# A change to a kernel

A Trainium2 kernel in raw Bass. Each change is traced through the code before it is run; then its result is given, and at the end why.

## The inputs

From the reference program:

~~~python
kernel_name = 'mk_conv_seq_d2_conv_nchw128_9ff37a'
~~~

The reference program's inputs, by name, type and shape:

~~~text
x: float32 [16, 128, 56, 56]
L0_conv_pos_w: float32 [128, 1, 3, 3]
L0_conv_pos_b: float32 [128]
L0_conv_ln1_g: float32 [128]
L0_conv_ln1_b: float32 [128]
L0_conv_qkv_w: float32 [128, 384]
L0_conv_qkv_b: float32 [384]
L0_conv_lepe_w: float32 [128, 1, 5, 5]
L0_conv_lepe_b: float32 [128]
L0_conv_wo_w: float32 [128, 128]
L0_conv_wo_b: float32 [128]
L0_conv_ln2_g: float32 [128]
L0_conv_ln2_b: float32 [128]
L0_conv_mlp_w1: float32 [128, 384]
L0_conv_mlp_b1: float32 [384]
L0_conv_mlp_w2: float32 [384, 128]
L0_conv_mlp_b2: float32 [128]
L1_conv_conv_w: float32 [128, 128, 3, 3]
L1_conv_conv_b: float32 [128]
L1_conv_gn_w: float32 [128]
L1_conv_gn_b: float32 [128]
L1_conv_in_proj_w: float32 [64, 16]
L1_conv_conv1d_w: float32 [32, 1, 4]
L1_conv_conv1d_b: float32 [32]
L1_conv_x_proj_w: float32 [33, 32]
L1_conv_dt_proj_w: float32 [32, 1]
L1_conv_dt_proj_b: float32 [32]
L1_conv_A_log: float32 [32, 16]
L1_conv_D: float32 [32]
L1_conv_out_proj_w: float32 [16, 32]
~~~

## The kernel

This version passes the check below. Parts that the changes do not touch are left out, as marked.

~~~python
from contextlib import ExitStack
import concourse.bass as bass
from concourse import mybir
FP32 = mybir.dt.float32
BF16 = mybir.dt.bfloat16
U32 = mybir.dt.uint32
ALU = mybir.AluOpType
ACT = mybir.ActivationFunctionType
AXX = mybir.AxisListType.X
IMGS, C, H, W = 16, 128, 56, 56
PIX = H * W
NWIN, WS = 7, 8
WPIX = WS * WS
P2 = NWIN * NWIN
STRIP = WS * W
# ... lines 16 to 19 left out
T, K, DI, NS, G = 8, 16, 32, 16, 4
# ... lines 21 to 23 left out
ONE = 1
TOK = T * C
HALF = NS // 2
NB = IMGS // G
EPS_LN, EPS_GN = 1e-6, 1e-5
_V = {}
def _columns():
    at = 0
# ... lines 32 to 38 left out
def layer0(nc, d, x3_dram, ys_dram):
    ctx = ExitStack()
    with ctx:
        def sb(name, shape, dt=FP32):
            return ctx.enter_context(nc.sbuf_tensor(name, shape, dt))
        sems = []
        def sem(name):
            sems.append(ctx.enter_context(nc.semaphore(name)))
            return sems[-1]
        bank = [ctx.enter_context(nc.psum_tensor(f"bank{i}", [C, 512], FP32)) for i in range(8)]
        vec = sb("vec", [C, NV])
        ident = sb("ident", [C, C])
# ... lines 51 to 89 left out
        VSLOTS = 4
# ... lines 91 to 93 left out
        on = sb("on", [C, 2, C])
        hid = sb("hid", [C, 2, MLP, STRIP])
        s_gate = sem("s_gate")
# ... lines 97 to 127 left out
        s_o = sem("s_o")
# ... lines 129 to 152 left out
        LQ = 3
        LROWS = H // (LQ + 1)
        LEPES = LEPE_TAPS * LQ
        LEAD, BODY = 5, 8
# ... lines 157 to 257 left out
        def _(act):
# ... lines 259 to 277 left out
            def window(b, w, par, i=None):
# ... lines 279 to 286 left out
                if i is None or i < NW:
# ... lines 288 to 291 left out
                    for hp in range(2):
                        nc.scalar.activation(prob[:, u, hp], bank[u][:, 256 * hp:256 * hp + 256], ACT.Exp,
                                             bias=nmax[:, u, hp:hp + 1], accum_out=psums[:, u, hp:hp + 1]
                                             ).then_inc(s_p, 1)
            with act.Fori(0, NB) as bq:
                with act.Fori(0, G) as bg:
# ... lines 298 to 310 left out
                    for j in range(2):
                        nc.scalar.activation(qw[:, j], bank[0][:, j * 64:j * 64 + P2], ACT.Identity,
                                             bias=fb[:, j:j + 1], scale=1.0 / WPIX).then_inc(s_qwe, 1)
                    for w in range(LEAD):
                        window(b, w, w % 2, w)
                    def tap_multiply(dy, dx):
# ... lines 317 to 319 left out
                        nc.scalar.activation(product(dx), vpad[:, bass.ds(dy + LQ * LROWS, LROWS), dx:dx + W], ACT.Copy,
                                             scale=vec[:, bass.ds(dy * 5 + dx + _V["lepe_w"][0], 1)]).then_inc(s_lm, 1)
# ... lines 322 to 337 left out
                    for s in range(SN):
                        for j in range(MLP):
# ... lines 340 to 342 left out
                            nc.scalar.activation(hid[:, s % 2, j], bank[3 + j][:, 0:STRIP], ACT.Gelu,
                                                 bias=fb[:, 3 + j:4 + j]).then_inc(s_g, 1)
# ... lines 345 to 349 left out
                    for s in range(SN):
                        act.wait_ge(s_cv, ONE + b * SN + s + 1)
                        p = bank[s % 2]
                        at = s * STRIP
                        lo, up = slice(0, 64), slice(64, 128)
                        n = STRIP if s < SN - 1 else STRIP - WPIX
                        nc.scalar.activation(ysb[lo, at:at + n], p[lo, 0:n], ACT.Identity, bias=v("conv_b", rows=lo))
                        if n < STRIP:
                            nc.scalar.activation(ysb[up, 0:WPIX], p[lo, n:STRIP], ACT.Identity,
                                                 bias=v("conv_b", rows=lo))
                        nc.scalar.activation(ysb[up, WPIX + at:WPIX + at + STRIP], p[up, 0:STRIP], ACT.Identity,
                                             bias=v("conv_b", rows=up)).then_inc(s_ys, 1)
# ... lines 362 to 366 left out
        def _(dve):
# ... lines 368 to 377 left out
            def lepe(b, dy, dx, part):
                src = vpad[:, bass.ds(dy + part * LROWS, LROWS), dx:dx + W]
                dst = oacc[:, part * LROWS:(part + 1) * LROWS, :]
# ... lines 381 to 419 left out
            with dve.Fori(0, NB) as bq:
                with dve.Fori(0, G) as bg:
# ... lines 422 to 486 left out
                    def residual(s):
                        dve.wait_ge(s_wo, ONE + b * SN + s + 1)
                        xs = x1[:, WS * s:WS * (s + 1), :].rearrange("c y x -> c (y x)")
                        nc.vector.scalar_tensor_tensor(out=xs, in0=bank[6 + s % 2][:, 0:STRIP], scalar=v("wo_b"),
                                                       in1=xs, op0=ALU.add, op1=ALU.add).then_inc(s_x2, 1)
# ... lines 492 to 500 left out
                    for s in range(SN):
# ... lines 502 to 504 left out
                        nc.vector.scalar_tensor_tensor(out=xs, in0=bank[6 + s % 2][:, 0:STRIP], scalar=v("mb2"),
                                                       in1=xs, op0=ALU.add, op1=ALU.add).then_inc(s_x3, 1)
        @block.tensor
        def _(pe):
# ... lines 509 to 518 left out
            with pe.Fori(0, NB) as bq:
                with pe.Fori(0, G) as bg:
# ... lines 521 to 572 left out
                    def window(w, par, slot, at, i=None):
# ... lines 574 to 591 left out
                        if i is None or 2 <= i <= NW + 1:
                            u = par
                            pe.wait_ge(s_pte, ONE + n - 1)
                            pe.wait_ge(s_vs[slot], ONE + 16 * TOPK * (b * len(range(slot, NW, VSLOTS)) + at))
                            if i is None or i >= 4:
                                pe.wait_ge(s_on, ONE + n - 3)
                            for hp in range(2):
                                for c in range(2):
                                    m = nc.tensor.matmul(bank[4 + u][:, 64 * hp:64 * hp + 64], pT[:, u, 2 * hp + c],
                                                         vsel[:, slot, c, 64 * hp:64 * hp + 64],
                                                         start=(c == 0), stop=(c == 1))
                            m.then_inc(s_o, 1)
                        if i is None or 1 <= i <= NW:
                            u = (par + 1) % 2
                            pe.wait_ge(s_p, ONE + 2 * n)
                            if i is None or i >= 3:
                                pe.wait_ge(s_pte, ONE + n - 2)
                            for hp in range(2):
                                for c in range(2):
                                    m = nc.tensor.transpose(bank[2 + u][:, C * (2 * hp + c):C * (2 * hp + c + 1)],
                                                            prob[:, u, hp, C * c:C * (c + 1)], ident[:, :])
# ... lines 613 to 615 left out
                    pe.sem_inc(s_gate, 1)
# ... lines 617 to 624 left out
                    def project(s):
                        if s >= 2:
                            pe.wait_ge(s_x2, ONE + b * SN + s - 1)
                        nc.tensor.matmul(bank[6 + s % 2][:, 0:STRIP], wo[:, :], strip_of(oacc, s),
                                         start=True, stop=False)
                        nc.tensor.matmul(bank[6 + s % 2][:, 0:STRIP], wo[:, :],
                                         att[:, NWIN * s:NWIN * (s + 1), :].rearrange("c w (y x) -> c y w x", y=WS),
                                         start=False, stop=True).then_inc(s_wo, 1)
# ... lines 633 to 635 left out
                    project(0)
                    project(1)
                    cen(0, 1)
                    for s in range(SN):
                        if s + 2 < SN:
                            project(s + 2)
# ... lines 642 to 663 left out
                    for s in range(SN):
# ... lines 665 to 667 left out
                        for k, (dy, dx) in enumerate(PTAPS):
# ... lines 669 to 672 left out
def sequences(nc, d, ys_dram, xr_dram):
    ctx = ExitStack()
    with ctx:
        def sb(name, shape, dt=FP32):
            return ctx.enter_context(nc.sbuf_tensor("b_" + name, shape, dt))
        sems = []
        def sem(name):
            sems.append(ctx.enter_context(nc.semaphore("b_" + name)))
            return sems[-1]
        acc = ctx.enter_context(nc.psum_tensor("b_acc", [C, TOK], FP32))
# ... lines 683 to 702 stand in the diff
        xc = sb("xc", [C, 2, T, C])
        zs = sb("zs", [C, 2, T, C])
        pre = sb("pre", [C, TOK])
# ... lines 706 to 712 stand in the diff
        bcs = sb("bcs", [3 * G * HALF, 2, 4, TOK], BF16)
# ... lines 714 to 724 stand in the diff
        s_yc = sem("yc")
        s_yr = sem("yr")
        s_t = sem("t")
        s_te = sem("te")
        s_x = sem("x")
        s_xe = sem("xe")
        s_z = sem("z")
        s_ze = sem("ze")
        s_d = sem("d")
        s_pre = sem("pre")
        s_el = sem("el")
# ... lines 736 to 746 stand in the diff
        s_st = sem("st")
        s_yd = sem("yd")
        s_y = sem("y")
        s_ym = sem("ym")
        s_o = sem("o")
        s_oe = sem("oe")
        s_os = sem("os")
        def v(name, i=0, n=1):
            at = _V[name][0] + i
            return vec[:, at:at + n]
# ... lines 757 to 777 stand in the diff
                for i in range(2):
# ... lines 779 to 788 stand in the diff
                             (wbc, "xp_bc"), (wout, "w_out"), (pickf, "pick")):
                sp.dma_start(dst[:, :], d[src]).then_inc(s_w, 16)
            sp.dma_start(wtap[:, :, :], d["taps"]).then_inc(s_w, 16)
# ... lines 792 to 798 stand in the diff
                                     ).then_inc(s_bcs, 16)
            def store(n):
                sp.wait_ge(s_oe, ONE + n + 1)
                sp.dma_start(xr_dram[bass.ds(n, 1)].rearrange("a c g p -> c (a g) p"), xo[:, :, :]).then_inc(s_os, 16)
            load(0)
            sp.wait_ge(s_yr, ONE + 1)
            load(1)
            split(0, 0)
            def body(n, par):
                if before_end(n, 2):
                    sp.wait_ge(s_yr, ONE + n + 2)
# ... lines 810 to 816 stand in the diff
            chunks(sp, body)
            store(NCH - 1)
# ... lines 819 to 862 stand in the diff
            act.preload_act_table_set("natural_log_exp_and_others")
# ... lines 864 to 923 stand in the diff
                        act.wait_ge(s_st, ONE + 2 * STEPS * n - 2 * STEPS + STEPS * (h + 1))
                for i in states:
                    nc.scalar.activation(dA[:, h, i, :], dt[:, C:TOK], ACT.Exp,
                                         scale=negA[:, HALF * h + i:HALF * h + i + 1]).then_inc(s_a, 1)
            def evac(n):
                act.wait_ge(s_o, ONE + n + 1)
                act.wait_ge(s_os, ONE + 16 * n)
# ... lines 931 to 970 stand in the diff
            dve.wait_ge(s_w, ONE + 16 * N_W)
            nc.vector.memset(wze[:, :, :], 0.0).then_inc(s_p1, 1)
            dve.wait_ge(s_p1, ONE + 1)
            for i in range(5):
                nc.vector.tensor_tensor(out=wtap[:, i], in0=wtap[:, i], in1=wx[:, :], op=ALU.mult)
            nc.vector.tensor_copy(wze[0:64, 0], wz[0:64, :])
            nc.vector.tensor_copy(wze[64:128, 1], wz[64:128, :])
            nc.vector.tensor_scalar(out=diag_d[:, :], in0=ident[:, :], scalar1=v("D"), scalar2=None, op0=ALU.mult)
            nc.vector.tensor_tensor(out=wdt[:, :], in0=wdt[:, :], in1=dtw[:, :], op=ALU.mult).then_inc(s_p1, 1)
            def front(n):
# ... lines 981 to 1007 stand in the diff
                        dve.wait_ge(s_st, ONE + 2 * STEPS * n + STEPS * h + j)
                    now = hh[:, h, :, C * t:C * (t + 1)]
                    if j % 2 == 0:
                        nc.vector.tensor_tensor(out=tmp[:, :, :], in0=dA[:, h, :, C * (t - 1):C * t],
                                                in1=hh[:, h, :, C * (t - 1):C * t], op=ALU.mult).then_inc(s_st, 1)
                    else:
                        nc.vector.tensor_tensor(out=now, in0=tmp[:, :, :], in1=now, op=ALU.add).then_inc(s_st, 1)
                    for f in between.get(j, ()):
# ... lines 1016 to 1038 stand in the diff
            pe.wait_ge(s_w, ONE + 16 * N_W)
            pe.wait_ge(s_p1, ONE + 2)
            pe.wait_ge(s_p2, ONE + 2)
            def turn(n):
# ... lines 1043 to 1049 stand in the diff
                                            ident[:, :])
                m.then_inc(s_t, 1)
            def pairs(out, w, shift, start, stop):
                m = 4 - shift
                return nc.tensor.matmul(out[:, C * shift:], w, yT[:, 0:m, :].rearrange("c q m -> c (q m)"),
                                        start=start, stop=stop)
            def conv_even(n, k):
                if k == 0:
                    pe.wait_ge(s_te, ONE + n + 1)
                    pe.wait_ge(s_ze, ONE + 2 * n)
                m = pairs(misc[1], wtap[:, 4 - k], k, k == 0, k == 2)
                if k == 2:
                    m.then_inc(s_x, 1)
            def conv_odd(n, k):
                m = pairs(misc[0], wtap[:, 1 - k], k, k == 0, k == 1)
                if k == 1:
                    m.then_inc(s_x, 1)
            def steps(n, par, h):
                pe.wait_ge(s_xe, ONE + 2 * n + 2)
                nc.tensor.matmul(misc[1 - h][:, :], wdt[:, :],
                                 xc[:, par, 4 * h:4 * h + 4, :].rearrange("c t m -> c (t m)"),
                                 start=True, stop=True).then_inc(s_d, 1)
            def bc(n, par, h):
                pe.wait_ge(s_pre, ONE + 2 * n + h + 1)
# ... lines 1074 to 1093 stand in the diff
                    pe.wait_ge(s_ym, ONE + n)
                m = nc.tensor.matmul(acc[:, HT * j:HT * (j + 1)], diag_d[:, :],
                                     xc[:, par, 4 * j:4 * j + 4, :].rearrange("c t m -> c (t m)"),
                                     start=True, stop=False)
                if j == 1:
# ... lines 1099 to 1123 stand in the diff
            for k in range(2):
                conv_odd(0, k)
            for h in range(2):
                steps(0, 0, h)
# ... lines 1128 to 1191 stand in the diff
        def sb(name, shape, dt=FP32):
            return ctx.enter_context(nc.sbuf_tensor("c_" + name, shape, dt))
        sems = []
        def sem(name):
            sems.append(ctx.enter_context(nc.semaphore("c_" + name)))
            return sems[-1]
# ... lines 1198 to 1212 left out
        s_gate = sem("gate")
        s_w = sem("w")
        s_x = [sem("x0"), sem("x1")]
        s_st = sem("st")
# ... lines 1217 to 1233 left out
        def _(sp):
# ... lines 1235 to 1251 left out
        def _(pool):
            for x in sems:
                pool.sem_inc(x, ONE)
            pool.sem_inc(s_res, FREE)
            for x in s_out:
                pool.sem_inc(x, 32)
        @block.tensor
        def _(pe):
            pe.wait_ge(s_w, ONE + 16 * N_W)
            def body(b, q, g, u):
                pe.wait_ge(s_st, ONE + STATS * (b + 1))
# ... lines 1263 to 1265 left out
        def _(act):
# ... lines 1267 to 1272 left out
            def body(b, q, g, u):
                act.preload_act_table_set("natural_log_exp_and_others")
                act.wait_ge(s_m, ONE + 2 * b + 2)
                nc.scalar.activation(rs[:, u], var[:, u], ACT.Ln, bias=eps[:, 0:1], scale=-1.0).then_inc(s_ln, 1)
                act.wait_ge(s_ln, ONE + 2 * b + 1)
                nc.scalar.activation(rs[:, u], rs[:, u], ACT.Exp, scale=-0.5).then_inc(s_ln, 1)
# ... lines 1279 to 1287 left out
        def _(dve):
            dve.wait_ge(s_w, ONE + 16 * N_W)
            nc.vector.memset(eps[:, :], EPS_GN)
            def body(b, q, g, u):
                dve.wait_ge(s_x[u], ONE + 16 * LOADS * (2 * q + g // 2 + 1))
                for j in range(7):
                    nc.vector.bn_stats(out=stats[:, u, j, :], in_=xr[:, u, STRIP * j:STRIP * (j + 1)]
                                       ).then_inc(s_st, 1)
                dve.wait_ge(s_st, ONE + STATS * b + 7)
                dve.sem_inc(s_gate, 1)
                nc.vector.bn_aggr(out=mv[:, u], in_=stats[:, u].rearrange("c j k -> c (j k)")).then_inc(s_st, 1)
                dve.wait_ge(s_st, ONE + STATS * b + 8)
                nc.vector.scalar_tensor_tensor(out=mv[:, u, 1:2], in0=mv[:, u, 0:1], scalar=mv[:, u, 0:1],
                                               in1=mv[:, u, 1:2], op0=ALU.mult, op1=ALU.add).then_inc(s_st, 1)
# ... lines 1302 to 1308 left out
                nc.vector.tensor_tensor(out=sc[:, u], in0=rs[:, u], in1=v("gn_w"), op=ALU.mult).then_inc(s_sc, 1)
# ... lines 1310 to 1327 left out
def kernel(**inputs):
# ... lines 1329 to 1351 left out
    wx, wz = np.zeros((2, G, K, G, DI), f32), np.zeros((2, G, K, G, DI), f32)
# ... lines 1353 to 1357 left out
    pick = np.zeros((3, G, HALF, HALF, G, DI), f32)
    cw = a[L1 + "conv1d_w"][:, 0, :]
    for g in range(G):
# ... lines 1361 to 1369 left out
        for m in range(4):
            at = 1 + NS * (m // 2) + HALF * (m % 2)
# ... lines 1372 to 1397 left out
~~~

## The check

Each version is built for the chip and then run in the instruction-level simulator with its race detector on. The run must end, and the outputs must be finite and agree with the reference within bounds. A version can fail by a data race, a semaphore race, a deadlock, NaN or inf, wrong values, a read of memory that it has not written, or a refusal by the build. The simulator fills memory that was never written with NaN and refuses most reads of bytes that still belong to an earlier tile.

## Change 1, to the kernel above

~~~diff
--- before.py
+++ after.py
@@ -683,20 +683,20 @@
         rep = [ctx.enter_context(nc.psum_tensor(f"b_rep{i}", [C, TOK], FP32)) for i in range(2)]
         misc = [ctx.enter_context(nc.psum_tensor(f"b_misc{i}", [C, 512], FP32)) for i in range(2)]
         NCH = NB * CHUNKS
+        CREPS = 3
         HT = TOK // 2
         vec = sb("vec", [C, NV])
         ident = sb("ident", [C, C])
         diag_d = sb("diag_d", [C, C])
         negA = sb("negA", [C, NS])
-        wx = sb("wx", [C, C])
         wz = sb("wz", [C, C])
         wtap = sb("wtap", [C, 5, C])
         wze = sb("wze", [C, 2, C])
         wdt = sb("wdt", [C, C])
-        dtw = sb("dtw", [C, C])
         wbc = sb("wbc", [C, C])
         wout = sb("wout", [C, G * K])
         pick = sb("pick", [3 * G * HALF, HALF, C], BF16)
+        nident = sb("nident", [C, C], BF16)
         yc = sb("yc", [C, G, CPX])
         yr = sb("yr", [C, T, G, K])
         yT = sb("yT", [C, 4, C])
@@ -706,7 +706,6 @@
         sp_ = sb("sp", [C, TOK])
         dt = pre
         uu = sb("uu", [C, TOK])
-        bcf = sb("bcf", [C, TOK])
         hi = sb("hi", [C, TOK], BF16)
         mid = sb("mid", [C, TOK], BF16)
         lo = sb("lo", [C, TOK], BF16)
@@ -714,11 +713,11 @@
         dA = sb("dA", [C, 2, HALF, TOK - C])
         hh = sb("hh", [C, 2, HALF, TOK])
         tmp = sb("tmp", [C, HALF, C])
-        crep = sb("crep", [C, 2, TOK])
+        wx, dtw = tmp[:, 0], tmp[:, 1]
+        crep = sb("crep", [C, CREPS, TOK])
         ym = sb("ym", [C, TOK])
         pickf = ym[0:3 * G * HALF, :]
         xo = sb("xo", [C, G, CPX])
-        s_gate = sem("gate")
         s_w = sem("w")
         s_p1 = sem("p1")
         s_p2 = sem("p2")
@@ -736,11 +735,14 @@
         s_dt = sem("dt")
         s_u = sem("u")
         s_bc = sem("bc")
-        s_bce = sem("bce")
-        s_sp = sem("spl")
+        s_hi = sem("hi")
+        s_nhi = sem("nhi")
+        s_mid = sem("mid")
+        s_nmid = sem("nmid")
+        s_lo = sem("lo")
         s_bcs = sem("bcs")
         s_rep = sem("rep")
-        s_use = [sem("use0"), sem("use1")]
+        s_use = sem("use")
         s_ce = sem("ce")
         s_pm = sem("pm")
         s_a = sem("a")
@@ -757,21 +759,37 @@
         N_W = 10
         STEPS = 2 * (T - 1)
         block = ctx.enter_context(nc.Block())
-        def early(n):
-            return isinstance(n, int) and n < 2
         POOLED = (1, 3, 5, 6, 7)
-        def base_b(n, h):
-            return 0 if h == 0 and isinstance(n, int) and n == 0 else 32 * n - 8 + 16 * h
-        def base_c(n, h):
-            if h == 1 and isinstance(n, int) and n == NCH - 1:
-                return 32 * NCH - 8
-            return 32 * n + 16 * (1 + h)
-        def half_b(n, h):
-            return 0 if h == 0 and isinstance(n, int) and n == 0 else 16 * n - 4 + 8 * h
-        def half_c(n, h):
-            return 16 * NCH - 4 if h == 1 and isinstance(n, int) and n == NCH - 1 else 16 * n + 8 * (1 + h)
-        def products(n, h, q):
-            return len(POOLED) * (2 * n + h) + q
+        DIRECT = (0, 2, 4)
+        SLOTS = (("p", 0), ("p", 1), ("p", 2), ("b", 0), ("b", 1), ("b", 2), ("b", 3), ("b", 4), ("p", 3), ("b", 5),
+                 ("b", 6), ("b", 7), ("p", 4), ("d", 0), ("d", 1), ("d", 2))
+        AHEAD = 3
+        NP, ND = len(POOLED), len(DIRECT)
+        SUMMED = (1, 3, 0, 5, 2, 6, 4, 7)
+        def is_first(n):
+            return isinstance(n, int) and n == 0
+        def is_last(n):
+            return isinstance(n, int) and n == NCH
+        def before_end(n, left):
+            return not isinstance(n, int) or n + left < NCH
+        def held(n, h):
+            if is_first(n) and h == 0:
+                return [s for s, (kind, _) in enumerate(SLOTS) if kind == "b"]
+            if is_last(n):
+                return [s for s, (kind, _) in enumerate(SLOTS) if kind != "b"]
+            return list(range(len(SLOTS)))
+        def made(n, h, s):
+            before = 0 if is_first(n) and h == 0 else 32 * n + 16 * h - 8
+            return ONE + before + held(n, h).index(s) + 1
+        def taken(n, h, s):
+            before = 0 if is_first(n) and h == 0 else (HALF + ND) * (2 * n + h) - ND
+            return ONE + before + len([x for x in held(n, h) if x <= s and SLOTS[x][0] != "p"])
+        def copied(n, h, q):
+            return ONE + NP * (2 * n + h - 1) + q + 1
+        def pooled(n, h, q):
+            return ONE + NP * (2 * n + h - 1) + q + 1
+        def all_b(n, h):
+            return taken(n, h, SLOTS.index(("b", HALF - 1)))
         def chunks(eng, body):
             body(0, 0)
             with eng.Fori(0, (NCH - 4) // 2) as k:
@@ -779,10 +797,6 @@
                     body(k * 2 + i + 1, (i + 1) % 2)
             for n in range(NCH - 3, NCH):
                 body(n, n % 2)
-        def is_first(n):
-            return isinstance(n, int) and n == 0
-        def before_end(n, left):
-            return not isinstance(n, int) or n + left < NCH
         @block.sync
         def _(sp):
             for dst, src in ((vec, "vecs"), (ident, "ident"), (wx, "wx"), (wz, "wz"), (wdt, "xp_dt"), (dtw, "dt_w"),
@@ -792,7 +806,7 @@
             def load(n):
                 sp.dma_start(yc[:, :, :], ys_dram[bass.ds(n, 1)].rearrange("a c g p -> c (a g) p")).then_inc(s_yc, 16)
             def split(n, par):
-                sp.wait_ge(s_sp, ONE + 4 * n + 4)
+                sp.wait_ge(s_lo, ONE + 2 * n + 2)
                 for part, src in enumerate((hi, mid, lo)):
                     for m in range(4):
                         sp.dma_start(bcs[32 * part:32 * part + 32, par, m, :], src[32 * m:32 * m + 32, :]
@@ -810,7 +824,7 @@
                     load(n + 2)
                 if before_end(n, 1):
                     if not is_first(n):
-                        sp.wait_ge(s_rep, ONE + base_c(n - 1, 1) + HALF)
+                        sp.wait_ge(s_rep, made(n, 0, SLOTS.index(("d", ND - 1))))
                     split(n + 1, 1 - par)
                 if not is_first(n):
                     store(n - 1)
@@ -819,44 +833,23 @@
             sp.wait_ge(s_os, ONE + 16 * NCH)
         @block.gpsimd
         def _(pool):
-            for x in sems:
+            for x in reversed(sems):
                 pool.sem_inc(x, ONE)
-            def reorder(n):
-                pool.wait_ge(s_yc, ONE + 16 * n + 16)
-                pool.wait_ge(s_t, ONE + n)
-                pool.sem_inc(s_gate, 1)
-                nc.gpsimd.tensor_copy(yr[:, :, :, :], yc[:, :, :].rearrange("c g (t k) -> c t g k", k=K)
-                                      ).then_inc(s_yr, 1)
-            def front(n, par):
-                pool.wait_ge(s_sp, ONE + 4 * n + 1)
-                nc.gpsimd.tensor_tensor(out=bcf[:, :], in0=bcf[:, :], in1=hi[:, :], op=ALU.subtract).then_inc(s_sp, 1)
-                pool.wait_ge(s_sp, ONE + 4 * n + 3)
-                nc.gpsimd.tensor_tensor(out=lo[:, :], in0=bcf[:, :], in1=mid[:, :], op=ALU.subtract).then_inc(s_sp, 1)
-                pool.wait_ge(s_dt, ONE + n + 1)
-                if not is_first(n):
-                    for x in s_use:
-                        pool.wait_ge(x, ONE + half_b(n - 1, 1) + HALF // 2)
-                nc.gpsimd.tensor_tensor(out=uu[:, :], in0=dt[:, :], in1=xc[:, par].rearrange("c t m -> c (t m)"),
-                                        op=ALU.mult).then_inc(s_u, 1)
-            def states_out(n, h):
-                pool.wait_ge(s_st, ONE + 2 * STEPS * n + STEPS * (h + 1))
+            def products(n, h):
+                half = 1 - h
+                done = 2 * n + h
+                pool.wait_ge(s_st, ONE + STEPS * done)
                 for q, i in enumerate(POOLED):
-                    pool.wait_ge(s_ce, ONE + products(n, h, q) + 1)
-                    now = hh[:, h, i, :]
-                    nc.gpsimd.tensor_tensor(out=now, in0=crep[:, (h + q) % 2, :], in1=now, op=ALU.mult).then_inc(s_pm, 1)
-            reorder(0)
-            front(0, 0)
-            reorder(1)
+                    pool.wait_ge(s_ce, copied(n, h, q))
+                    now = hh[:, half, i, :]
+                    nc.gpsimd.tensor_tensor(out=now, in0=crep[:, q % CREPS, :], in1=now, op=ALU.mult
+                                            ).then_inc(s_pm, 1)
             def body(n, par):
                 if not is_first(n):
-                    states_out(n - 1, 1)
-                if before_end(n, 1):
-                    front(n + 1, 1 - par)
-                states_out(n, 0)
-                if before_end(n, 2):
-                    reorder(n + 2)
+                    products(n, 0)
+                products(n, 1)
             chunks(pool, body)
-            states_out(NCH - 1, 1)
+            products(NCH, 0)
         @block.scalar
         def _(act):
             act.wait_ge(s_w, ONE + 16 * N_W)
@@ -864,60 +857,63 @@
             nc.scalar.activation(negA[:, :], v("alog", 0, NS), ACT.Exp).then_inc(s_p2, 1)
             act.wait_ge(s_p2, ONE + 1)
             nc.scalar.activation(negA[:, :], negA[:, :], ACT.Copy, scale=-1.0)
+            nc.scalar.activation(nident[:, :], ident[:, :], ACT.Copy, scale=-1.0)
             nc.scalar.activation(pick[:, :, :].rearrange("k n c -> k (n c)"), pickf[:, :], ACT.Copy).then_inc(s_p2, 1)
             act.wait_ge(s_p2, ONE + 2)
+            def reorder(n):
+                act.wait_ge(s_yc, ONE + 16 * n + 16)
+                act.wait_ge(s_t, ONE + n)
+                nc.scalar.activation(yr[:, :, :, :], yc[:, :, :].rearrange("c g (t k) -> c t g k", k=K), ACT.Copy
+                                     ).then_inc(s_yr, 1)
             def turned(n):
                 act.wait_ge(s_t, ONE + n + 1)
                 nc.scalar.activation(yT[:, :, :].rearrange("c q m -> c (q m)"), misc[0][:, :], ACT.Copy).then_inc(s_te, 1)
             def copy_c(n, h, q):
-                i = POOLED[q]
-                act.wait_ge(s_rep, ONE + base_c(n, h) + i + 1)
-                if not (is_first(n) and h == 0 and q < 2):
-                    act.wait_ge(s_pm, ONE + products(n, h, q) - 1)
-                nc.scalar.activation(crep[:, (h + q) % 2, :], rep[i % 2][:, :], ACT.Copy).then_inc(s_ce, 1)
-                act.wait_ge(s_ce, ONE + products(n, h, q) + 1)
-                act.sem_inc(s_use[i % 2], 1)
-            def front(n, par, copy=lambda q: None):
+                slot = SLOTS.index(("p", q))
+                act.wait_ge(s_rep, made(n, h, slot))
+                if q >= CREPS:
+                    act.wait_ge(s_pm, pooled(n, h, q - CREPS))
+                elif not (is_first(n) and h == 1):
+                    act.wait_ge(s_pm, pooled(n, h, q) - NP + (NP - 1 - q) // CREPS * CREPS)
+                nc.scalar.activation(crep[:, q % CREPS, :], rep[slot % 2][:, :], ACT.Copy).then_inc(s_ce, 1)
+            def convolved(n, par):
                 for h in range(2):
                     act.wait_ge(s_x, ONE + 2 * n + h + 1)
-                    if h == 0 and not early(n):
+                    if h == 0 and not (isinstance(n, int) and n < 2):
                         act.wait_ge(s_yd, ONE + n - 1)
                     nc.scalar.activation(xc[:, par, h:T:2, :], misc[1 - h][:, :].rearrange("c (q m) -> c q m", m=C),
                                          ACT.Silu, bias=v("c1b")).then_inc(s_xe, 1)
+            def stepped(n):
                 for h in range(2):
-                    copy(h)
                     act.wait_ge(s_d, ONE + 2 * n + h + 1)
                     if h == 0:
                         act.wait_ge(s_u, ONE + n)
                     nc.scalar.activation(pre[:, HT * h:HT * (h + 1)], misc[1 - h][:, :], ACT.Identity, bias=v("dtb")
                                          ).then_inc(s_pre, 1)
-                for h in range(2):
-                    for q in ((2,), (3, 4))[h]:
-                        copy(q)
-                    act.wait_ge(s_bc, ONE + 2 * n + h + 1)
-                    if h == 0:
-                        act.wait_ge(s_sp, ONE + 4 * n)
-                    nc.scalar.activation(bcf[:, HT * h:HT * (h + 1)], misc[1 - h][:, :], ACT.Copy).then_inc(s_bce, 1)
-                act.wait_ge(s_bce, ONE + 2 * n + 2)
-                act.wait_ge(s_bcs, ONE + 16 * 12 * n)
-                nc.scalar.activation(hi[:, :], bcf[:, :], ACT.Copy).then_inc(s_sp, 1)
-                act.wait_ge(s_pre, ONE + 2 * n + 2)
-                nc.scalar.activation(sp_[:, :], pre[:, :], ACT.Abs).then_inc(s_el, 1)
-                act.preload_act_table_set("natural_log_exp_and_others")
-                act.wait_ge(s_el, ONE + 3 * n + 1)
-                nc.scalar.activation(sp_[:, :], sp_[:, :], ACT.Exp, scale=-1.0).then_inc(s_el, 1)
-                act.wait_ge(s_el, ONE + 3 * n + 2)
-                nc.scalar.activation(sp_[:, :], sp_[:, :], ACT.Ln, bias=1.0).then_inc(s_el, 1)
-                act.wait_ge(s_sp, ONE + 4 * n + 2)
-                nc.scalar.activation(mid[:, :], bcf[:, :], ACT.Copy).then_inc(s_sp, 1)
+            def part(n, h, dst, ready, done):
+                act.wait_ge(ready, ONE + 2 * n + h + 1)
+                if h == 0:
+                    act.wait_ge(s_bcs, ONE + 16 * 12 * n)
+                nc.scalar.activation(dst[:, HT * h:HT * (h + 1)], misc[1 - h][:, :], ACT.Copy).then_inc(done, 1)
+            def softplus(n, k):
+                if k == 0:
+                    act.wait_ge(s_pre, ONE + 2 * n + 2)
+                    act.wait_ge(s_dt, ONE + n)
+                    nc.scalar.activation(sp_[:, :], pre[:, :], ACT.Abs).then_inc(s_el, 1)
+                elif k == 1:
+                    act.wait_ge(s_el, ONE + 3 * n + 1)
+                    nc.scalar.activation(sp_[:, :], sp_[:, :], ACT.Exp, scale=-1.0).then_inc(s_el, 1)
+                else:
+                    act.wait_ge(s_el, ONE + 3 * n + 2)
+                    nc.scalar.activation(sp_[:, :], sp_[:, :], ACT.Ln, bias=1.0).then_inc(s_el, 1)
             def gates(n, par):
                 for h in range(2):
                     act.wait_ge(s_z, ONE + 2 * n + h + 1)
-                    if h == 0 and not early(n):
+                    if h == 0 and not (isinstance(n, int) and n < 2):
                         act.wait_ge(s_ym, ONE + n - 1)
                     nc.scalar.activation(zs[:, par, h:T:2, :], misc[h][:, :].rearrange("c (q m) -> c q m", m=C),
                                          ACT.Silu).then_inc(s_ze, 1)
-            def decay(n, h, states=range(HALF)):
+            def decay(n, h, states):
                 if 0 in states:
                     act.wait_ge(s_dt, ONE + n + 1)
                     if not is_first(n):
@@ -931,40 +927,64 @@
                 nc.scalar.activation(xo[:, :, :].rearrange("c g (t k) -> c t g k", t=T),
                                      misc[1][:, :].rearrange("c (t g k) -> c t g k", t=T, g=G), ACT.Copy
                                      ).then_inc(s_oe, 1)
+            def exp_set():
+                act.preload_act_table_set("natural_log_exp_and_others")
+            reorder(0)
             turned(0)
-            front(0, 0)
-            decay(0, 0)
+            convolved(0, 0)
+            stepped(0)
+            exp_set()
+            for k in range(3):
+                softplus(0, k)
+            for dst, ready, done in ((hi, s_bc, s_hi), (mid, s_nhi, s_mid), (lo, s_nmid, s_lo)):
+                for h in range(2):
+                    part(0, h, dst, ready, done)
+            reorder(1)
+            decay(0, 0, range(HALF))
             gates(0, 0)
             def body(n, par):
                 first, more = is_first(n), before_end(n, 1)
-                act.preload_act_table_set("natural_log_exp_and_others")
+                exp_set()
                 decay(n, 1, range(3))
                 if more:
                     turned(n + 1)
-                decay(n, 1, range(3, HALF))
-                copy = (lambda q: None) if first else (lambda q: copy_c(n - 1, 1, q))
+                if not first:
+                    copy_c(n, 0, 3)
+                decay(n, 1, range(3, 6))
+                if not first:
+                    copy_c(n, 0, 4)
+                decay(n, 1, range(6, HALF))
                 if more:
-                    front(n + 1, 1 - par, copy)
-                else:
-                    for q in range(len(POOLED)):
-                        copy(q)
-                copy_c(n, 0, 0)
-                if more:
-                    decay(n + 1, 0, range(2))
-                copy_c(n, 0, 1)
+                    convolved(n + 1, 1 - par)
+                    stepped(n + 1)
+                    exp_set()
+                    for h in range(2):
+                        part(n + 1, h, hi, s_bc, s_hi)
+                    for k in range(3):
+                        softplus(n + 1, k)
+                    for h in range(2):
+                        part(n + 1, h, mid, s_nhi, s_mid)
+                    for h in range(2):
+                        part(n + 1, h, lo, s_nmid, s_lo)
+                for q in range(AHEAD):
+                    copy_c(n, 1, q)
+                for q in range(AHEAD, NP):
+                    copy_c(n, 1, q)
                 if not first:
                     evac(n - 1)
-                for q in range(2, 4):
-                    if more:
-                        decay(n + 1, 0, range(2 * q - 2, 2 * q))
-                    copy_c(n, 0, q)
-                copy_c(n, 0, 4)
+                if before_end(n, 2):
+                    reorder(n + 2)
                 if more:
-                    decay(n + 1, 0, range(6, 8))
                     gates(n + 1, 1 - par)
+                    exp_set()
+                    decay(n + 1, 0, range(4))
+                for q in range(AHEAD):
+                    copy_c(n + 1, 0, q)
+                if more:
+                    decay(n + 1, 0, range(4, HALF))
             chunks(act, body)
-            for q in range(len(POOLED)):
-                copy_c(NCH - 1, 1, q)
+            for q in range(AHEAD, NP):
+                copy_c(NCH, 0, q)
             evac(NCH - 1)
         @block.vector
         def _(dve):
@@ -981,27 +1001,33 @@
                 dve.wait_ge(s_el, ONE + 3 * n + 3)
                 nc.vector.scalar_tensor_tensor(out=dt[:, :], in0=pre[:, :], scalar=0.0, in1=sp_[:, :], op0=ALU.max,
                                                op1=ALU.add).then_inc(s_dt, 1)
+            def inputs(n, par):
+                dve.wait_ge(s_dt, ONE + n + 1)
+                dve.wait_ge(s_xe, ONE + 2 * n + 2)
+                nc.vector.tensor_tensor(out=uu[:, :], in0=dt[:, :], in1=xc[:, par].rearrange("c t m -> c (t m)"),
+                                        op=ALU.mult).then_inc(s_u, 1)
             def gate(n, par):
                 dve.wait_ge(s_y, ONE + NS * n + NS)
                 dve.wait_ge(s_ze, ONE + 2 * n + 2)
+                if not is_first(n):
+                    dve.wait_ge(s_o, ONE + n)
                 nc.vector.tensor_tensor(out=ym[:, :], in0=acc[:, :], in1=zs[:, par].rearrange("c t m -> c (t m)"),
                                         op=ALU.mult).then_inc(s_ym, 1)
-            ADDED = (0, 2, 1, 4, 3, 5, 6, 7)
             def states_in(n, h, i):
-                dve.wait_ge(s_rep, ONE + base_b(n, h) + i + 1)
+                slot = SLOTS.index(("b", i))
+                dve.wait_ge(s_rep, made(n, h, slot))
                 if not is_first(n):
-                    dve.wait_ge(s_y, ONE + NS * n - NS + HALF * h + ADDED.index(i) + 1)
-                nc.vector.tensor_tensor(out=hh[:, h, i, :], in0=rep[i % 2][:, :], in1=uu[:, :], op=ALU.mult
-                                        ).then_inc(s_use[i % 2], 1)
-            def states_out(n, h, i):
-                dve.wait_ge(s_rep, ONE + base_c(n, h) + i + 1)
-                nc.vector.tensor_tensor(out=hh[:, h, i, :], in0=rep[0][:, :], in1=hh[:, h, i, :], op=ALU.mult
-                                        ).then_inc(s_use[0], 1)
-            BETWEEN = ((0, 1), (2, 4), (4, 8))
+                    dve.wait_ge(s_y, ONE + NS * n - NS + HALF * h + SUMMED.index(i) + 1)
+                nc.vector.tensor_tensor(out=hh[:, h, i, :], in0=rep[slot % 2][:, :], in1=uu[:, :], op=ALU.mult
+                                        ).then_inc(s_use, 1)
+            def states_out(n, h, q):
+                slot = SLOTS.index(("d", q))
+                now = hh[:, 1 - h, DIRECT[q], :]
+                dve.wait_ge(s_rep, made(n, h, slot))
+                nc.vector.tensor_tensor(out=now, in0=rep[slot % 2][:, :], in1=now, op=ALU.mult).then_inc(s_use, 1)
             def recur(n, h, between):
                 dve.wait_ge(s_a, ONE + NS * n + HALF * (h + 1))
-                for x in s_use:
-                    dve.wait_ge(x, ONE + half_b(n, h) + HALF // 2)
+                dve.wait_ge(s_use, all_b(n, h))
                 for j in range(STEPS):
                     t = j // 2 + 1
                     if j > 0:
@@ -1016,23 +1042,29 @@
                         f()
                 dve.wait_ge(s_st, ONE + 2 * STEPS * n + STEPS * (h + 1))
             front(0)
+            inputs(0, 0)
             def body(n, par):
                 dve.wait_ge(s_u, ONE + n + 1)
                 for i in range(HALF):
                     states_in(n, 0, i)
-                recur(n, 0, {} if is_first(n) else
-                      {j: [lambda i=i: states_out(n - 1, 1, i)] for i, j in BETWEEN})
+                if not is_first(n):
+                    states_out(n, 0, 0)
+                    states_out(n, 0, 1)
+                recur(n, 0, {} if is_first(n) else {0: [lambda: states_out(n, 0, 2)]})
                 for i in range(HALF):
                     states_in(n, 1, i)
-                between = {j: [lambda i=i: states_out(n, 0, i)] for i, j in BETWEEN}
                 if not is_first(n):
-                    between[0] = [lambda: gate(n - 1, 1 - par)]
+                    gate(n - 1, 1 - par)
+                states_out(n, 1, 0)
+                states_out(n, 1, 1)
+                between = {0: [lambda: states_out(n, 1, 2)]}
                 if before_end(n, 1):
                     between[2] = [lambda: front(n + 1)]
+                    between[4] = [lambda: inputs(n + 1, 1 - par)]
                 recur(n, 1, between)
             chunks(dve, body)
-            for i, j in BETWEEN:
-                states_out(NCH - 1, 1, i)
+            for q in range(ND):
+                states_out(NCH, 0, q)
             gate(NCH - 1, (NCH - 1) % 2)
         @block.tensor
         def _(pe):
@@ -1043,7 +1075,6 @@
                 pe.wait_ge(s_yr, ONE + n + 1)
                 if not is_first(n):
                     pe.wait_ge(s_ze, ONE + 2 * n - 1)
-                pe.sem_inc(s_gate, 1)
                 for q in range(4):
                     m = nc.tensor.transpose(misc[0][:, C * q:C * (q + 1)],
                                             yr[:, 2 * q:2 * q + 2].rearrange("c b g k -> c (b g k)"),
@@ -1074,20 +1105,44 @@
                 nc.tensor.matmul(misc[1 - h][:, :], wbc[:, :],
                                  xc[:, par, 4 * h:4 * h + 4, :].rearrange("c t m -> c (t m)"),
                                  start=True, stop=True).then_inc(s_bc, 1)
+            def less(n, h, src, taken_, done):
+                pe.wait_ge(taken_, ONE + 2 * n + h + 1)
+                nc.tensor.matmul(misc[1 - h][:, :], nident[:, :], src[:, HT * h:HT * (h + 1)], start=False, stop=True,
+                                 skip_group_check=True).then_inc(done, 1)
             def gates(n, h, projected):
                 if h == 1 and projected:
                     pe.wait_ge(s_oe, ONE + n - 1)
                 else:
-                    pe.wait_ge(s_bce, ONE + 2 * n + 2)
+                    pe.wait_ge(s_lo, ONE + 2 * n + 2)
                 pairs(misc[h], wze[:, h], 0, True, True).then_inc(s_z, 1)
-            def repeat(n, par, c, h, i):
-                if not c and h == 0 and i == 0:
-                    pe.wait_ge(s_bcs, ONE + 192 * n + 192)
-                if not (is_first(n) and c == 0 and h == 0 and i < 2):
-                    pe.wait_ge(s_use[i % 2], ONE + (half_c if c else half_b)(n, h) + i // 2)
+            def repeat(n, par, h, s):
+                if s not in held(n, h):
+                    return
+                kind, q = SLOTS[s]
+                here = held(n, h)
+                if kind == "b":
+                    i, of, block_ = q, par, h
+                    if h == 0 and q == 0:
+                        pe.wait_ge(s_bcs, ONE + 192 * n + 192)
+                else:
+                    i = (POOLED if kind == "p" else DIRECT)[q]
+                    of, block_ = (par if h == 1 else 1 - par), 2 + (1 - h)
+                prior = [x for x in here if x < s and x % 2 == s % 2]
+                if prior:
+                    at, was = (n, h), prior[-1]
+                elif is_first(n) and h == 0:
+                    at = None
+                else:
+                    at = (n, 0) if h == 1 else (n - 1, 1)
+                    was = [x for x in held(*at) if x % 2 == s % 2][-1]
+                if at is not None:
+                    if SLOTS[was][0] == "p":
+                        pe.wait_ge(s_ce, copied(*at, SLOTS[was][1]))
+                    else:
+                        pe.wait_ge(s_use, taken(*at, was))
                 for j in range(2):
-                    m = nc.tensor.matmul(rep[i % 2][:, HT * j:HT * (j + 1)], pick[:, i],
-                                         bcs[:, par, 2 * c + h, HT * j:HT * (j + 1)], start=True, stop=True)
+                    m = nc.tensor.matmul(rep[s % 2][:, HT * j:HT * (j + 1)], pick[:, i],
+                                         bcs[:, of, block_, HT * j:HT * (j + 1)], start=True, stop=True)
                 m.then_inc(s_rep, 1)
             def skip(n, par, j):
                 if j == 0:
@@ -1099,25 +1154,21 @@
                     m.then_inc(s_yd, 1)
             def add(n, h, i):
                 if i in POOLED:
-                    pe.wait_ge(s_pm, ONE + products(n, h, POOLED.index(i)) + 1)
+                    pe.wait_ge(s_pm, pooled(n, h, POOLED.index(i)))
                 else:
-                    pe.wait_ge(s_use[0], ONE + half_c(n, h) + i // 2 + 1)
+                    pe.wait_ge(s_use, taken(n, h, SLOTS.index(("d", DIRECT.index(i)))))
                 for j in range(2):
-                    m = nc.tensor.matmul(acc[:, HT * j:HT * (j + 1)], ident[:, :], hh[:, h, i, HT * j:HT * (j + 1)],
-                                         start=False, stop=(h == 1 and i == HALF - 1))
+                    m = nc.tensor.matmul(acc[:, HT * j:HT * (j + 1)], ident[:, :],
+                                         hh[:, 1 - h, i, HT * j:HT * (j + 1)],
+                                         start=False, stop=(h == 0 and i == SUMMED[-1]))
                 m.then_inc(s_y, 1)
-            AFTER_C = ((), (), (0,), (), (2, 1), (), (4, 3), ())
-            AFTER_B = {1: 5, 3: 6, 5: 7}
-            def late(n, h, i):
-                if i in AFTER_B:
-                    add(n, h, AFTER_B[i])
-            def project(n, tokens):
+            def project(n):
                 pe.wait_ge(s_ym, ONE + n + 1)
-                for t in tokens:
+                pe.wait_ge(s_lo, ONE + 2 * min(n + 3, NCH) if isinstance(n, int) else ONE + 2 * n + 6)
+                for t in range(T):
                     m = nc.tensor.matmul(misc[1][:, G * K * t:G * K * (t + 1)], ym[:, C * t:C * (t + 1)], wout[:, :],
                                          start=True, stop=True)
-                    if t == T - 1:
-                        m.then_inc(s_o, 1)
+                m.then_inc(s_o, 1)
             turn(0)
             for k in range(3):
                 conv_even(0, k)
@@ -1128,64 +1179,73 @@
             for h in range(2):
                 bc(0, 0, h)
             for h in range(2):
+                less(0, h, hi, s_hi, s_nhi)
+            for h in range(2):
+                less(0, h, mid, s_mid, s_nmid)
+            for h in range(2):
                 gates(0, h, False)
             def body(n, par):
                 first, more = is_first(n), before_end(n, 1)
                 other = 1 - par
-                for i in range(HALF):
-                    repeat(n, par, 0, 0, i)
+                def after(i):
                     if not first:
-                        late(n - 1, 0, i)
-                    if more:
-                        if i == 6:
-                            turn(n + 1)
-                        if i == 7:
-                            conv_even(n + 1, 0)
-                for i in range(HALF):
-                    if not first:
-                        repeat(n - 1, other, 1, 1, i)
-                    if more:
-                        for k in range(2) if i < 2 else ():
-                            if i == 0:
-                                conv_even(n + 1, 1 + k)
-                            else:
-                                conv_odd(n + 1, k)
-                        if 2 <= i < 4:
-                            steps(n + 1, other, i - 2)
-                        if i in (5, 7):
-                            bc(n + 1, other, i // 2 - 2)
-                    if not first:
-                        for k in AFTER_C[i]:
-                            add(n - 1, 1, k)
-                for i in range(HALF):
-                    repeat(n, par, 0, 1, i)
-                    if not first:
-                        late(n - 1, 1, i)
-                for i in range(HALF):
-                    repeat(n, par, 1, 0, i)
-                    if i < 2:
-                        skip(n, par, i)
-                    for k in AFTER_C[i]:
-                        add(n, 0, k)
-                    if i == 3 and not first:
-                        pe.wait_ge(s_bce if more else s_ze, ONE + 2 * n + (3 if more else 2))
-                        project(n - 1, range(T))
-                    if more and i == 5:
-                        gates(n + 1, 0, False)
-                    if more and i == 7:
-                        gates(n + 1, 1, not first)
+                        add(n, 0, SUMMED[i])
+                for s in range(AHEAD, len(SLOTS)):
+                    repeat(n, par, 0, s)
+                    if more and s == 4:
+                        turn(n + 1)
+                    if more and s in (9, 10, 11):
+                        conv_even(n + 1, s - 9)
+                    if more and s in (12, 13):
+                        conv_odd(n + 1, s - 12)
+                after(0)
+                after(1)
+                if more:
+                    for h in range(2):
+                        steps(n + 1, other, h)
+                after(2)
+                after(3)
+                if more:
+                    for h in range(2):
+                        bc(n + 1, other, h)
+                after(4)
+                if more:
+                    for h in range(2):
+                        less(n + 1, h, hi, s_hi, s_nhi)
+                after(5)
+                after(6)
+                if more:
+                    for h in range(2):
+                        less(n + 1, h, mid, s_mid, s_nmid)
+                for s in range(AHEAD):
+                    repeat(n, par, 1, s)
+                after(7)
+                for s in range(AHEAD, len(SLOTS)):
+                    repeat(n, par, 1, s)
+                for j in range(2):
+                    skip(n, par, j)
+                add(n, 1, SUMMED[0])
+                add(n, 1, SUMMED[1])
+                if not first:
+                    project(n - 1)
+                add(n, 1, SUMMED[2])
+                if more:
+                    gates(n + 1, 0, False)
+                add(n, 1, SUMMED[3])
+                if more:
+                    gates(n + 1, 1, not first)
+                for i in SUMMED[4:7]:
+                    add(n, 1, i)
+                for s in range(AHEAD):
+                    repeat(n + 1, other, 0, s)
+                add(n, 1, SUMMED[7])
             chunks(pe, body)
-            last = NCH - 1
-            for i in AFTER_B:
-                late(last, 0, i)
-            for i in range(HALF):
-                repeat(last, last % 2, 1, 1, i)
-                for k in AFTER_C[i]:
-                    add(last, 1, k)
-            for i in AFTER_B:
-                late(last, 1, i)
-            pe.wait_ge(s_oe, ONE + last)
-            project(last, range(T))
+            for s in range(AHEAD, len(SLOTS)):
+                repeat(NCH, NCH % 2, 0, s)
+            for i in SUMMED:
+                add(NCH, 0, i)
+            pe.wait_ge(s_oe, ONE + NCH - 1)
+            project(NCH - 1)
 def normalise(nc, d, x3_dram, xr_dram, out):
     ctx = ExitStack()
     with ctx:
~~~

### Trace

1. The hunks, in order.
- `CREPS = 3`; `wx`, `dtw` become `tmp[:, 0]`, `tmp[:, 1]`; bf16 `nident` added; `bcf` removed; `crep` grows to 3 slots.
- `s_gate`, `s_bce`, `s_sp` removed; `s_hi`, `s_nhi`, `s_mid`, `s_nmid`, `s_lo` added; one `s_use`.
- New counters `held`, `made`, `taken`, `copied`, `pooled`, `all_b` over 16 `SLOTS`.
- SP: `split` waits on `s_lo`; new `s_rep` wait.
- Pool: only `products`; seeding order reversed.
- ACT: takes `reorder`; `part` writes `hi`, `mid`, `lo` from `misc`; new body order.
- DVE: `inputs` writes `uu`; `gate` waits on `s_o`.
- PE: `less` accumulates onto `misc`; `repeat`, `add`, `project` rewritten.

2. Counters. `held(0,0)` is the 8 "b" slots and `made(0,1,s)` starts at 16-8=8; `made(1,0,s)` starts at 24 = 8+16. `taken(0,1)` starts at 11-3=8, `taken(1,0)` at 19 = 8+11. PE issues slots in order 0..15. DVE's order b0..b7, d0, d1, d2 is slots 3-7, 9-11, 13-15, rising. At `NCH`, held is 0,1,2,8,12,13,14,15, and `taken` counts three "d". `copied(0,1,0)` = ONE+1. These agree with the increments. `s_y` order is add(0,1), add(1,0), add(1,1): half 0 of chunk n holds counts 16n+1..16n+8, so `states_in(1,0,i)` waiting `NS*n-NS+SUMMED.index(i)+1` meets add(0,1,i), which reads `hh[:,0]`.

3. `wx`/`dtw` in `tmp`. DVE reads them in setup; the last setup op increments `s_p1`, PE waits `s_p1 >= ONE+2`, and the first `tmp` write in `recur` follows `s_rep` from PE. Closed through that chain.

4. `nident`. ACT writes it, the next ACT op increments `s_p2` to ONE+2, and PE waits on that at its start. bf16 against bf16 `hi` is a legal pair. In `less`, `start=False` follows `bc` with `start=True` on the same whole bank, so the bits are set and it adds; the Trainium skill, PSUM, states that `last_mm` leaves them set. `less` waits `s_hi`, `part(mid)` waits `s_nhi`, per h on separate banks.

5. `yr`, `uu`, `pre`. `reorder(n)` waits `s_t >= ONE+n`, the transposes of turn(n-1). `inputs(n+1)` runs inside `recur(n,1)`, which began with `dve.wait_ge(s_use, all_b(n,1))`, covering every `uu` reader. `stepped(n)` waits `s_u >= ONE+n`; the `dt` readers `decay(n-1,1)` are earlier ACT ops, whose completion PE sees only indirectly: `convolved` follows them on ACT and `steps` waits `s_xe`, so the write follows.

6. `crep`. Slots by q: 0,1,2,0,1. q=3 waits pooled q=0, q=4 waits q=1. For q=0 the offset is -5+(4//3)*3=-2, the previous q=3; q=1 gives previous q=4; q=2 gives -5+0, previous q=2. Each is the last reader of that slot.

7. Does the body deadlock? PE body n, h=0: slot 10 waits copy q=3, slot 14 copy q=4. ACT: `turned(n+1)` needs `turn` at s=4; copy 3 needs slot 8 and pooled q=0, which needs `recur(n-1,1)` finished; copy 4 needs slot 12; `convolved` needs convs at s=9..13. `conv_even` k=0 waits `s_te` and `s_ze >= ONE+2n+2`, from gates(n) in the previous ACT body. `after(0)` needs pooled 0; `after(2)` is i=0, d0, before `recur`. `after(6)` is i=4, d2, run after step 0 of `recur(n,0)`, which needs `decay(n,0,4..7)` from the previous ACT body. In h=1, slot 2 waits copy q=0, after ACT's `lo` parts, which need `less(mid)`, issued earlier. Copy (n,1,3) needs `recur(n,0)` done, which needs no PE work. `states_in(n,1,7)` needs add(n,0,7), issued before slot 3. No cycle so far.

8. `project(n-1)` in body n waits `s_lo >= ONE + 2(n-1)+6` = ONE+2n+4. `lo` parts for chunks 0..n+1 give 2(n+2) = 2n+4, issued in ACT body n before the copies. For the static form: project(0), n+3=3, needs 6?

9. Resolving step 8. Static form is `2*min(n+3, NCH)`; for project(0) that is 6. Dynamic form at argument m gives 2m+6, also 6 at m=0. project(0) runs in body 1, where chunks 0,1,2 have `lo` done: 6. Step 8's sum with body n=1 gives 2+4=6. The forms agree; in the last bodies the cap 2·NCH is the total. This wait frees `misc[1]` and `misc[0]` from the `lo` reads before `project` writes `misc[1]`.

10. `misc[1]` in the last body (n=NCH-1, `more` false): project(NCH-2) overwrites `misc[1]`. Earlier users: evac(NCH-3) of project(NCH-3), and gates(NCH-1,1) read by ACT in body NCH-2. The old `pe.wait_ge(s_ze, 2n+2)` is removed. Is it covered? PE slot 2 of `(n,0)` waited copy(n,0,0), which ACT issues after `gates(n)` and `evac(n-2)` in body n-1; ACT's queue is strict FIFO by the PSUM page, and `s_ce` fires on that later op's completion. Also `s_ym` for chunk n-1 is waited. Covered by that chain.

11. `misc` elsewhere. gates(n+1,0) writes `misc[0]` after `s_lo`; gates(n+1,1) waits `s_oe >= ONE+n`, evac(n-1). In the prologue and body 0 both wait `s_lo`. `steps` waits `s_xe` 2n+2, both banks read. `bc` h=0 writes `misc[1]` after `s_pre` h=0. `turn(n)` waits `s_ze >= 2n-1`, the `misc[0]` read. `conv_odd` follows the `s_te` wait of `conv_even`.

12. `ym`, `acc`. `gate(n)` waits `s_o >= ONE+n`, project(n-1). gate(n-1) needs project(n-2) from the previous PE body, so no cycle. `skip(n)` waits `s_ym >= ONE+n`, gate(n-1), placed after b7 on DVE; slots 13, 14 wait b7 and copy 4, slot 15 waits d0, after the gate, whose own waits need only add(n,0,7) from this PE body. `stop` falls on add(n+1,0,7), the last.

13. `bcs`, `hi`. `split(n+1,1-par)` waits `made(n,0,15)`, the last read of parity 1-par. For body 1: 24+16 matches slot 15. `part` waits `s_bcs >= 192n`; `hi` rewrite against `less` of the previous chunk is ordered through `s_nhi`/`s_nmid` waits on ACT. `sp_`: `softplus` waits `s_dt >= ONE+n`. Does front(n+1) overwrite `dt` safely? It waits `s_el`, after the `Abs` read.

14. `hh`. Pool waits `s_st >= STEPS*(2n+h)`: recur(n,0) gives 28n+14, matching h=1. DVE `states_out(n,0,·)` follows the closing `s_st` wait of the previous `recur`. `decay(n+1,0)` waits `s_dt` n+2, from front inside `recur(n,1)`, which needs `decay(n,1)`, earlier on ACT.

15. Semaphore seeding. Each wait includes ONE, and a real increment could stand in for a late seed. `reversed(sems)` seeds `s_w` last, with `s_gate` gone. ACT, DVE and PE wait `s_w >= ONE+160`, which needs that last seed, so their increments follow all seeds. SP does not: `load(0)` increments `s_yc` by 16; ACT's wait ONE+16 needs both. SP's waits on `s_yr`, `s_lo` are at ONE+1, ONE+2, needing seed and producer together. `s_t >= ONE+0` is met by the seed alone, with `turn(0)` held behind `s_yr`.

16. Space: removed 0.5+0.5+4 KiB, added 0.25+4 KiB; a net decrease.

17. Weighing. No count disagrees and no cycle appears. The riskiest new access is `less` accumulating onto a bank ACT has just read, closed by `pe.wait_ge(taken_, ...)`; next is `project` in the last body, closed through `s_ce`. The forecast is a pass.

Verdict before the run: it passes the check (chance of passing: 62 in 100).

### Result

The version passed the check. It also gave the right result on a Trainium2 chip.

## Why change 1 passed

A near version failed with a semaphore race:

~~~text
SemaphoreRace: Activation (I-4535) waits for semaphore $166 b_d >= 2, which can be met by Pool (I-4270) (incremented it to 1), PE (I-6419) (incremented it to 2) and also by PE (I-6419) (incremented it to 2), PE (I-6421) (incremented it to 3): on hardware the wait may pass after either.
~~~

From that version to this one:

~~~diff
--- before.py
+++ after.py
@@ -834,5 +834,5 @@
         @block.gpsimd
         def _(pool):
-            for x in sems:
+            for x in reversed(sems):
                 pool.sem_inc(x, ONE)
             def products(n, h):
~~~

Every semaphore starts at zero and Pool raises each to ONE while the other engines already run. A wait for `ONE + 1` is ambiguous where two real increments can meet it before that seed lands. `for x in reversed(sems):` rules this out. With `s_gate` removed, `s_w` is the first semaphore created, so its seed comes last. ACT, DVE and PE open with `wait_ge(s_w, ONE + 16 * N_W)`, that is 161. Ten loads give 160, so the wait needs that last seed, and every compute increment follows all the seeds.

In the near version `s_w` is seeded first. ACT's wait `b_d >= 2` is likely `act.wait_ge(s_d, ONE + 2 * n + h + 1)` at n=0, h=0. It can be met by seed plus I-6419, or by I-6419 plus I-6421, likely the two `steps(0, 0, h)` matmuls. The message names two sets that can meet the wait; for increments of 1, as here, this follows: an increment that a wait does not count must be ordered after the wait or after the increments that it counts.

The earlier kernel also seeded in forward order. There Pool ran `reorder(0)` after the seeds, and `turn(0)` waited on its `s_yr`. Moving `reorder` to ACT removed that chain.

In both named cases I-6419 has completed, so this pair likely reads no stale data on a chip (not run).

The trace in hindsight. The forecast was right. Step 15 decided it: `s_w` is seeded last and the `ONE+160` wait needs that seed. It did not name the chain that had gone, Pool's `reorder(0)` feeding `s_yr`.

Step 3 is incomplete in "the last setup op increments `s_p1`" as cover for the `wx` reads. That op reads `dtw`, not `wx`. The five `wtap` multiplies increment nothing themselves and are covered by that last op's `s_p1` increment, which follows them in DVE queue order.

Step 4's `nident` argument, step 5's `decay(n-1,1)` argument and step 10's `s_ce` chain take a later ACT completion to cover earlier ACT accesses. The PSUM page states that the queue is FIFO. The passes show no failure there.

Step 7 is false in "which needs no PE work": after the first chunk, `states_out(n, 0, 2)` runs inside `recur(n, 0)` and waits for PE's slot 15 of `(n, 0)`. PE issues that slot earlier in the same body, so no cycle follows.

To carry over. When one engine seeds semaphores at the start and a change moves that engine's first work elsewhere, check that every increment that a wait does not count is still ordered after the wait or after the increments that it counts, the seed among them, for example through an opening wait that needs the last seed.
